# Rescheduling of the last batch: engine choice, slot tables and the ordered tail of the final token block

A Trainium2 kernel in Tile, reviewed for correctness before it was run.

## The reference

~~~python
import numpy as np
import jax
import jax.numpy as jnp
def _softmax(x, axis=-1):
    return jax.nn.softmax(x, axis=axis)
def _gelu(x):
    return jax.nn.gelu(x, approximate=True)
def _silu(x):
    return jax.nn.silu(x)
def _sigmoid(x):
    return jax.nn.sigmoid(x)
def _layernorm(x, axis=-1, eps=1e-05):
    m = jnp.mean(x, axis=axis, keepdims=True)
    v = jnp.var(x, axis=axis, keepdims=True)
    return (x - m) / jnp.sqrt(v + eps)
def _scatter_add(tgt, idx, src, axis=0):
    return tgt.at[idx].add(src)
def _segment_sum(src, seg, n):
    return jax.ops.segment_sum(src, seg, n)
kernel_name = 'mk_adaln_d1_jaxref_r4_ba4b26'
def setup_inputs(seed: int=0):
    np.random.seed(seed)
    _w = jnp.asarray
    def _L0_attn_setup():
        import jax, jax.numpy as jnp
        import numpy as np
        NUM_HEADS = 16
        key = jax.random.key(seed)
        k1, k2, k3, k4 = jax.random.split(key, 4)
        B, N, D = (4, 512, 256)
        inputs = jax.random.normal(k1, (B, N, D), dtype=jnp.float32)
        w_in = jax.random.normal(k2, (3 * D, D), dtype=jnp.float32) * D ** (-0.5)
        w_out = jax.random.normal(k3, (D, D), dtype=jnp.float32) * D ** (-0.5)
        b_out = jax.random.normal(k4, (D,), dtype=jnp.float32) * 0.02
        return {'inputs': inputs, 'w_in': w_in, 'w_out': w_out, 'b_out': b_out}
    _L0_attn_in = _L0_attn_setup()
    def _L0_ffn_setup():
        import jax, jax.numpy as jnp
        import numpy as np
        DIM = 256
        def _reference_tuple_inner(x, W_r, W_k, W_v, mu_r, mu_k):
            B, T, C = x.shape
            x_prev = jnp.concatenate([jnp.zeros((B, 1, C), x.dtype), x[:, :-1, :]], axis=1)
            xr = mu_r * x + (1.0 - mu_r) * x_prev
            xk = mu_k * x + (1.0 - mu_k) * x_prev
            r = jax.nn.sigmoid(jnp.einsum('btc,dc->btd', xr, W_r))
            k = jnp.einsum('btc,dc->btd', xk, W_k)
            k_act = jnp.square(jax.nn.relu(k))
            out = r * jnp.einsum('btc,dc->btd', k_act, W_v)
            new_state = x[:, -1, :]
            return (out, new_state)
        key = jax.random.key(seed)
        ks = jax.random.split(key, 6)
        B, T, C = (8, 512, DIM)
        x = jax.random.normal(ks[0], (B, T, C), dtype=jnp.float32)
        s = 1.0 / np.sqrt(C)
        W_r = jax.random.uniform(ks[1], (C, C), jnp.float32, -s, s)
        W_k = jax.random.uniform(ks[2], (C, C), jnp.float32, -s, s)
        W_v = jax.random.uniform(ks[3], (C, C), jnp.float32, -s, s)
        mu_r = jax.random.uniform(ks[4], (C,), jnp.float32)
        mu_k = jax.random.uniform(ks[5], (C,), jnp.float32)
        return {'x': x, 'W_r': W_r, 'W_k': W_k, 'W_v': W_v, 'mu_r': mu_r, 'mu_k': mu_k}
    _L0_ffn_in = _L0_ffn_setup()
    _L0_c = _w((lambda *s: np.random.randn(*s).astype(np.float32) * 0.05)(8, 256))
    _L0_wmod = _w((lambda *s: np.random.randn(*s).astype(np.float32) * 0.05)(256, 6 * 256) * 256 ** (-0.5))
    _d = {'L0_attn_inputs': _L0_attn_in['inputs'], 'L0_attn_w_in': _L0_attn_in['w_in'], 'L0_attn_w_out': _L0_attn_in['w_out'], 'L0_attn_b_out': _L0_attn_in['b_out'], 'L0_ffn_W_r': _L0_ffn_in['W_r'], 'L0_ffn_W_k': _L0_ffn_in['W_k'], 'L0_ffn_W_v': _L0_ffn_in['W_v'], 'L0_ffn_mu_r': _L0_ffn_in['mu_r'], 'L0_ffn_mu_k': _L0_ffn_in['mu_k'], 'L0_c': _L0_c, 'L0_wmod': _L0_wmod}
    _x0 = _d['L0_attn_inputs']
    _d['L0_attn_inputs'] = jax.random.normal(jax.random.fold_in(jax.random.key(seed), 1), (8, 1024, 256), dtype=_x0.dtype)
    del _x0
    return _d
def reference(L0_attn_inputs, L0_attn_w_in, L0_attn_w_out, L0_attn_b_out, L0_ffn_W_r, L0_ffn_W_k, L0_ffn_W_v, L0_ffn_mu_r, L0_ffn_mu_k, L0_c, L0_wmod):
    def _L0_attn_ref(inputs, w_in, w_out, b_out):
        import jax, jax.numpy as jnp
        import numpy as np
        NUM_HEADS = 16
        B, N, D = inputs.shape
        H = NUM_HEADS
        Hd = D // H
        qkv = jnp.einsum('bnd,ed->bne', inputs, w_in)
        q, k, v = jnp.split(qkv, 3, axis=-1)
        q = q.reshape(B, N, H, Hd).transpose(0, 2, 1, 3)
        k = k.reshape(B, N, H, Hd).transpose(0, 2, 1, 3)
        v = v.reshape(B, N, H, Hd).transpose(0, 2, 1, 3)
        scores = jnp.einsum('bhqd,bhkd->bhqk', q, k) * Hd ** (-0.5)
        causal = jnp.triu(jnp.ones((N, N), dtype=bool), k=1)
        scores = jnp.where(causal, -jnp.inf, scores)
        attn = jax.nn.softmax(scores, axis=-1)
        out = jnp.einsum('bhqk,bhkd->bhqd', attn, v)
        out = out.transpose(0, 2, 1, 3).reshape(B, N, D)
        return jnp.einsum('bnd,ed->bne', out, w_out) + b_out
    def _L0_ffn_ref(x, W_r, W_k, W_v, mu_r, mu_k):
        import jax, jax.numpy as jnp
        import numpy as np
        DIM = 256
        def _reference_tuple_inner(x, W_r, W_k, W_v, mu_r, mu_k):
            B, T, C = x.shape
            x_prev = jnp.concatenate([jnp.zeros((B, 1, C), x.dtype), x[:, :-1, :]], axis=1)
            xr = mu_r * x + (1.0 - mu_r) * x_prev
            xk = mu_k * x + (1.0 - mu_k) * x_prev
            r = jax.nn.sigmoid(jnp.einsum('btc,dc->btd', xr, W_r))
            k = jnp.einsum('btc,dc->btd', xk, W_k)
            k_act = jnp.square(jax.nn.relu(k))
            out = r * jnp.einsum('btc,dc->btd', k_act, W_v)
            new_state = x[:, -1, :]
            return (out, new_state)
        return _reference_tuple_inner(x, W_r, W_k, W_v, mu_r, mu_k)[0]
    x = L0_attn_inputs
    mod = (_silu(L0_c) @ L0_wmod).reshape(L0_c.shape[0], 6, 1, -1)
    sa, ca, ga, sb, cb, gb = (mod[:, 0], mod[:, 1], mod[:, 2], mod[:, 3], mod[:, 4], mod[:, 5])
    ga = (2 * (ga >= 0) - 1) * jnp.maximum(jnp.abs(ga), 0.25)
    gb = (2 * (gb >= 0) - 1) * jnp.maximum(jnp.abs(gb), 0.25)
    h = _layernorm(x, axis=-1) * (1 + ca) + sa
    x = x + ga * _L0_attn_ref(h, L0_attn_w_in, L0_attn_w_out, L0_attn_b_out)
    h = _layernorm(x, axis=-1) * (1 + cb) + sb
    x = x + gb * _L0_ffn_ref(h, L0_ffn_W_r, L0_ffn_W_k, L0_ffn_W_v, L0_ffn_mu_r, L0_ffn_mu_k)
    return x
_drawn_inputs = setup_inputs
def setup_inputs(seed=0):
    import zlib
    import numpy as np
    out = dict(_drawn_inputs(seed))
    spreads = {}
    factors = {'L0_attn_b_out': 25.454,
     'L0_ffn_W_r': 8.0,
     'L0_ffn_W_k': 3.02,
     'L0_ffn_W_v': 2.769,
     'L0_ffn_mu_r': 8.0,
     'L0_ffn_mu_k': 5.006}
    for name, (base, spread) in spreads.items():
        noise = np.random.default_rng([zlib.crc32(name.encode()), seed]).standard_normal(out[name].shape)
        drawn = base * np.exp(spread * noise) if base else spread * noise
        out[name] = jnp.asarray(drawn.astype(out[name].dtype))
    for name, factor in factors.items():
        out[name] = (out[name] * factor).astype(out[name].dtype)
    return out
~~~

## The kernel before

This version passed the check below.

Parts that the change does not touch are left out, as marked.

~~~python
from contextlib import ExitStack
import concourse.bass as bass
import concourse.tile as tile
from concourse import mybir
from concourse.masks import make_identity
from concourse._compat import with_exitstack
F32 = mybir.dt.float32
AF = mybir.ActivationFunctionType
ALU = mybir.AluOpType
AX = mybir.AxisListType
PSUM = bass.MemoryType.PSUM
P = 128
B, N, D = 8, 1024, 256
H, HD = 16, 16
DC = D // P
CW = 512
NC = N // CW
NT = CW // P
HG = 4
NG = H // HG
ST = 32
SP = 8
EPS = 1e-5
SCALE = HD**-0.5
MASKED = -1e30
VW = H * (HD + 1) + ST - HD - 1
KEPT = 4
STEPS = {
# ... lines 29 to 39 left out
WHOLE = tuple(range(NT))
ORDER = ("a", "b", "c", "d", "e", *WHOLE)
ORDER_S = ("a", 0, "b", "e", "c", "d", 1, 2, 3)
FIRST, LAST = ("a", "f", "g"), ("e", "h", "i")
LAG = 9
PIECES = {0: NT, 1: 2 * NT}
GROUPS = {
# ... lines 47 to 51 left out
GROUPS_APART = {
# ... lines 53 to 74 left out
):
    nc = tc.nc
    const = ctx.enter_context(tc.tile_pool(name="const", bufs=1))
    sb = ctx.enter_context(tc.tile_pool(name="sb", bufs=1))
    dram = ctx.enter_context(tc.tile_pool(name="dram", bufs=1, space=bass.MemoryType.DRAM))
    ps_t = ctx.enter_context(tc.tile_pool(name="ps_t", bufs=4, space=PSUM))
    ps_s = ctx.enter_context(tc.tile_pool(name="ps_s", bufs=2, space=PSUM))
    def bank(name):
        return ps_t.tile([P, CW], F32, tag="t", name=name)
    late = [False]
    def bank_apart(name):
        if late[0]:
            return ps_s.tile([P, 2, CW], F32, tag="s", name=name)[:, 0, :]
# ... lines 88 to 91 left out
    class InOrder:
        def __init__(self, engine, always=False):
            self.engine, self.always = engine, always
        def __getattr__(self, name):
            f = getattr(self.engine, name)
            def g(*args, **kwargs):
                made = f(*args, **kwargs)
                if self.always or strict[0] or start[0]:
                    before = issued.get(id(self))
                    if before:
                        tc.add_manual_dep(
# ... lines 103 to 115 left out
    due = []
    def later(f, steps=1, urgent=False):
        if strict[0]:
            due.append((clock[0] + steps, not urgent, f))
# ... lines 120 to 126 left out
    A = {(b, c): {} for b in range(B) for c in range(NC)}
    G = [dict() for _ in range(B)]
    U = [dict() for _ in range(B * NG)]
    def tokens(ap, b, c):
        return ap[b, c * CW : (c + 1) * CW, :].rearrange("(t p) d -> p t d", p=P)
    def load_xa(b, c):
        place = dict(tag="xb", bufs=3) if (b, c) == (0, 1) else dict(tag="xa")
        A[b, c]["xa"] = sb.tile([P, NT, D], F32, name=f"xa{b}_{c}", **place)
        sync.dma_start(A[b, c]["xa"], tokens(x, b, c))
    load_xa(0, 0)
    def load(ap, cols, name):
        t = const.tile([P, DC, cols], F32, tag=name, name=name)
# ... lines 139 to 142 left out
    for n, k in enumerate((0, 1, 3, 4)):
        wm.append(sb.tile([P, DC, D], F32, tag="w", bufs=8, name=f"wm{n}"))
# ... lines 145 to 149 left out
    for c in range(DC):
        padded.append(
            sb.tile([P, 2 * H, ST], F32, tag="mix", bufs=2, name=f"padded{c}")
# ... lines 153 to 166 left out
    wqk_sb = const.tile([P, DC, 2 * D], F32, tag="wqk_sb", name="wqk_sb")
    wv_sb = load(wv, D, "wv_sb")
    wgate = const.tile([P, DC, 2, D], F32, tag="wgate", name="wgate")
# ... lines 170 to 178 left out
    mus = const.tile([P, 2, DC], F32, tag="mus", name="mus")
    for n, mu in enumerate((mu_r, mu_k)):
        sync.dma_start(mus[:, n, :], mu.rearrange("(c p) -> p c", p=P))
    b_bc = const.tile([P, D], F32, tag="b_bc", name="b_bc")
    sync.dma_start(b_bc, b_out.partition_broadcast(P))
    ident = const.tile([P, P], F32, tag="ident", name="ident")
    make_identity(nc, ident)
    m_half = const.tile([P, NT], F32, tag="m_half", name="m_half")
    pool.memset(m_half, -0.5)
    q_of, k_of = [], []
    for u in range(KEPT):
        q_of.append(const.tile([P, N], F32, tag=f"q{u}", name=f"q{u}"))
        k_of.append(const.tile([P, N], F32, tag=f"k{u}", name=f"k{u}"))
    zero = const.tile([P, 1], F32, tag="zero", name="zero")
    one = const.tile([P, 1], F32, tag="one", name="one")
# ... lines 194 to 199 left out
    for n in range(2 * NC):
        v_of.append(const.tile([P, NT, VW], F32, tag=f"v{n}", name=f"v{n}"))
    padded_of = [
        [
            [
                dram.tile([NC, 2 * HG, ST, CW], F32, tag=f"pad{m}{n}{half}", name=f"pad{m}{n}{half}")
# ... lines 206 to 211 left out
    def clear_dram(m, half):
        for n, of in enumerate((q_of[3], k_of[3])):
            for c in range(NC):
                sync.dma_start(padded_of[m][n][half][c, :, HD:, :], of[:, :CW])
    def clear_v(n):
        to = v_of[n].rearrange("p t e -> p (t e)")
        act.copy(to, one.to_broadcast([P, NT * VW]))
    def strips(t):
        return t.rearrange("(j s) n -> j s n", s=ST)
# ... lines 221 to 224 left out
    modT = const.tile([P, 4, DC, B], F32, tag="modT", name="modT")
    sg = const.tile([P, DC, B], F32, tag="sg", name="sg")
    def modulation(n0):
        pm = bank(f"pm{n0}")
        for n in (n0, n0 + 1):
            for f in range(DC):
                at = ((n - n0) * DC + f) * B
                for c in range(DC):
                    pe.matmul(
                        pm[:, at : at + B],
                        wm[n][:, c, f * P : (f + 1) * P],
                        scT[:, c, :],
# ... lines 237 to 243 left out
    SHIFT_A, SCALE_A, SHIFT_B, SCALE_B = range(4)
    gates_of = dram.tile([B, 2 * D], F32, tag="gates", name="gates")
    def gates():
        pg = bank("pg")
        for c in range(DC):
            pe.matmul(
                pg[:B, :],
                scT[:, c, :],
# ... lines 252 to 255 left out
        both = sb.tile([B, 2, 2 * D], F32, tag="h", bufs=2, name="gates")
        sign, gate = both[:, 0, :], both[:, 1, :]
        act.activation(gate, pg[:B, :], AF.Abs)
        act.copy(sign, pg[:B, :])
        pool.tensor_scalar(sign, sign, 0.0, 2.0, ALU.is_ge, ALU.mult)
        pool.tensor_scalar_max(gate, gate, 0.25)
        pool.tensor_scalar_add(sign, sign, -1.0)
        pool.tensor_mul(gate, gate, sign)
        pool.tensor_scalar_mul(gate[:, D:], gate[:, D:], 0.5)
        later(lambda: sync.dma_start(gates_of, gate))
    def rows_of_gates(b):
        G[b]["gates"] = sb.tile([P, 2 * D], F32, tag="gates", name=f"gates{b}")
        sync.dma_start(G[b]["gates"], gates_of[b, :].partition_broadcast(P))
    def fold(b, n):
        gate = G[b]["gates"]
        name, of = (("wo", wo_sb), ("wv", wfv_sb))[n]
        G[b][name] = sb.tile([P, DC, D], F32, tag=f"{name}b", bufs=2, name=f"{name}b{b}")
        for c in range(DC):
            pool.tensor_mul(G[b][name][:, c, :], of[:, c, :], gate[:, n * D : (n + 1) * D])
        if n == 0:
            G[b]["bias"] = sb.tile([P, D], F32, tag="biasb", bufs=2, name=f"biasb{b}")
            pool.tensor_mul(G[b]["bias"], b_bc, gate[:, :D])
    def statistics(xt, S, tag, half):
        if half == 0:
            S["st"] = sb.tile([P, NT, 6], F32, tag="st", bufs=2, name=f"st{tag}")
            S["mv"] = sb.tile([P, NT, 2], F32, tag="mv", bufs=2, name=f"mv{tag}")
            S["rs"] = sb.tile([P, NT], F32, tag="rs", bufs=2, name=f"rs{tag}")
            S["away"] = sb.tile([P, NT], F32, tag="away", bufs=2, name=f"away{tag}")
        st, mv, rs = S["st"], S["mv"], S["rs"]
        for t in (2 * half, 2 * half + 1):
            dve.bn_stats(st[:, t, :], xt[:, t, :])
            dve.bn_aggr(mv[:, t, :], st[:, t, :])
        of = slice(2 * half, 2 * half + 2)
        dve.tensor_scalar_add(rs[:, of], mv[:, of, 1], EPS)
        pool.tensor_tensor(rs[:, of], rs[:, of], m_half[:, of], ALU.pow)
        away = S["away"][:, of]
        pool.tensor_mul(away, mv[:, of, 0], rs[:, of])
        pool.tensor_scalar_mul(away, away, -1.0)
    def normalise(xt, S, tag, half):
        if half == 0:
            S["h"] = sb.tile([P, NT, D], F32, tag="h", bufs=2, name=f"h{tag}")
        h, mv, rs = S["h"], S["mv"], S["rs"]
        for t in (2 * half, 2 * half + 1):
            if strict[0]:
                act.activation(
                    h[:, t, :],
                    xt[:, t, :],
                    AF.Identity,
                    bias=S["away"][:, t : t + 1],
                    scale=rs[:, t : t + 1],
                )
            else:
                dve.tensor_scalar(
                    h[:, t, :],
# ... lines 310 to 312 left out
                    ALU.subtract,
                    ALU.mult,
                )
    def transposed(h, to, b, d, shift, scale, name):
        pt = bank(name)
        for t in range(NT):
            pe.transpose(
                pt[:, t * P : (t + 1) * P], h[:, t, d * P : (d + 1) * P], ident
            )
        by, at = modT[:, scale, d, b : b + 1], modT[:, shift, d, b : b + 1]
        if d and shift == SHIFT_A:
            dve.tensor_scalar(to, pt, by, at, ALU.mult, ALU.add)
        else:
            act.activation(to, pt, AF.Identity, bias=at, scale=by)
    def rows(to, lhs, rhs, ts):
        for n, t in enumerate(ts):
            for d in range(DC):
                pe.matmul(
                    to[:, n * D : (n + 1) * D],
                    lhs[:, d, t * P : (t + 1) * P],
# ... lines 333 to 336 left out
    def prep(b, c):
        S = A[b, c]
# ... lines 339 to 347 left out
        def turn():
            S["hT"] = sb.tile([P, DC, CW], F32, tag="hT", bufs=2, name=f"hT{b}_{c}")
            for d in range(DC):
                name = f"pta{b}_{c}_{d}"
                transposed(S["h"], S["hT"][:, d, :], b, d, SHIFT_A, SCALE_A, name)
        def qk(n, half):
            pq = bank(f"pq{b}_{c}_{n}_{half}")
            at = n * D + half * P
            for d in range(DC):
                pe.matmul(
                    pq,
                    wqk_sb[:, d, at : at + P],
                    S["hT"][:, d, :],
                    start=(d == 0),
                    stop=(d == DC - 1),
                )
            w = sb.tile([P, CW], F32, tag="qk", bufs=2, name=f"qk{b}_{c}_{n}_{half}")
            if n == 0:
                act.mul(w, pq, SCALE)
            else:
                act.copy(w, pq)
            later(lambda: sync.dma_start(padded_of[b % 2][n][half][c, :, :HD, :], w))
        def v(t0):
            pv = bank(f"pv{b}_{c}_{t0}")
            rows(pv, S["hT"], wv_sb, (t0, t0 + 1))
            to = v_of[(b * NC + c) % (2 * NC)]
            act.copy(
                to[:, t0 : t0 + 2, : H * (HD + 1)].rearrange(
                    "p t (h e) -> p t h e", e=HD + 1
                )[:, :, :, :HD],
                pv.rearrange("p (t h e) -> p t h e", t=2, e=HD),
            )
        return dict(
            stats0=lambda: stats(0),
            stats1=lambda: stats(1),
            norm0=lambda: norm(0),
            norm1=lambda: norm(1),
            turn=turn,
            q0=lambda: qk(0, 0),
            k0=lambda: qk(1, 0),
# ... lines 388 to 392 left out
    def direct(c, n, g):
        pq = bank(f"pd{c}_{n}_{g}")
        for d in range(DC):
            pe.matmul(
                pq,
                padded[d][:, n * H + g * HG : n * H + (g + 1) * HG, :].rearrange("p h e -> p (h e)"),
# ... lines 399 to 403 left out
        if n == 0:
            act.mul(to, pq, SCALE)
        else:
            act.activation(to, pq, AF.Identity, bias=below)
    def to_chip(u):
        b, g = divmod(u, NG)
# ... lines 410 to 415 left out
    def maxima(u, k, half):
        V = U[u]
        q, kk = q_of[u % KEPT], k_of[u % KEPT]
        js = (2 * half, 2 * half + 1)
        pp = ps_s.tile([P, 2, CW], F32, tag="s", name=f"pp{u}_{k}_{half}")
        parts, at = [], 0
        for c, i, diagonal in STEPS[k]:
            if ("max", c) not in V:
                V["max", c] = sb.tile(
# ... lines 425 to 465 left out
    def join(u, c):
        V = U[u]
# ... lines 468 to 470 left out
    def subtract(u, c):
        V = U[u]
# ... lines 473 to 478 left out
        row = sb.tile([HG, CW], F32, tag="mrow", name=f"mrow{u}_{c}")
# ... lines 480 to 491 left out
    def weights(u, k, half):
        diagonal = STEPS[k][0][2]
        V = U[u]
        q, kk = q_of[u % KEPT], k_of[u % KEPT]
        js = (2 * half, 2 * half + 1)
        pw = [ps_t.tile([P, CW], F32, tag="t", name=f"pw{u}_{k}_{j}") for j in js]
# ... lines 498 to 511 left out
        def exponentials():
            w = sb.tile([P, 2, CW], F32, tag="w", bufs=8, name=f"w{u}_{k}_{half}")
# ... lines 514 to 532 left out
    def attend(u, k):
        c, steps, _ = groups_of(u)[k]
        V = U[u]
# ... lines 536 to 551 left out
        if ("o", c) not in V:
            V["o", c] = sb.tile([P, CW], F32, tag="o", bufs=3, name=f"o{u}_{c}")
            act.copy(V["o", c], po)
        elif strict[0]:
            more = sb.tile([P, CW], F32, tag="more", bufs=2, name=f"more{u}_{k}")
# ... lines 557 to 560 left out
    def gather(u, c):
        V = U[u]
        b, g = divmod(u, NG)
        S = A[b, c]
        if g == 0:
            S["oT"] = sb.tile([P, DC, CW], F32, tag=f"oT{c}", bufs=2, name=f"oT{b}_{c}")
        if g % 2 == 0:
            S["od"] = dram.tile([2 * HG, ST, CW], F32, tag="od", bufs=4, name=f"od{u}_{c}")
# ... lines 569 to 574 left out
    def turn_sums(u, c):
# ... lines 576 to 579 left out
        inv = sb.tile([P, NT, HG], F32, tag="few", bufs=2, name=f"inv{u}_{c}")
        dve.reciprocal(inv, pt.rearrange("p (t j s) -> p t j s", t=NT, s=ST)[:, :, :, HD])
        wide = sb.tile([P, NT, HG, ST], F32, tag="over", bufs=2, name=f"wide{u}_{c}")
# ... lines 583 to 608 left out
    def spread_sums(b, c, d):
        S = A[b, c]
        S["few", d] = sb.tile([2 * HG * SP, CW // SP], F32, tag="few", bufs=2, name=f"few{b}_{c}_{d}")
# ... lines 612 to 615 left out
    def write_over(b, c, d):
        S = A[b, c]
        over = dram.tile([2 * HG, CW], F32, tag="over", bufs=4, name=f"over{b}_{c}_{d}")
        sync.dma_start(over.rearrange("h (s q) -> (h s) q", s=SP), S["few", d])
        S["overs", d] = over
    def read_over(b, c, d):
        S = A[b, c]
        S["over", d] = sb.tile([P, CW], F32, tag="over", bufs=2, name=f"ov{b}_{c}_{d}")
        sync.dma_start(
            S["over", d],
            S["overs", d].unsqueeze(1).to_broadcast([2 * HG, HD, CW]),
        )
    def divide(b, c, d):
        S = A[b, c]
        pool.tensor_mul(S["oT"][:, d, :], S["oT"][:, d, :], S["over", d])
    def post(b, c):
        S = A[b, c]
        before = {}
        def load_xb():
            S["x"] = sb.tile([P, NT, D], F32, tag="xb", bufs=3, name=f"xb{b}_{c}")
            sync.dma_start(S["x"], tokens(x, b, c))
        def bias():
            for t in range(NT):
                pool.tensor_add(S["x"][:, t, :], S["x"][:, t, :], G[b]["bias"])
        def flat(t0):
            return S["x"][:, t0 : t0 + 2, :].rearrange("p t e -> p (t e)")
        def project(t0):
            py = bank_apart(f"py{b}_{c}_{t0}")
            rows(py, S["oT"], G[b]["wo"], (t0, t0 + 1))
            dve.tensor_add(flat(t0), flat(t0), py)
        def stats(half):
            statistics(S["x"], S, f"b{b}_{c}", half)
        def norm(half):
            normalise(S["x"], S, f"b{b}_{c}", half)
        def turn():
            S["h2T"] = sb.tile([P, DC, CW + 1], F32, tag="h2T", name=f"h2T{b}_{c}")
            if c == 0:
                pool.memset(S["h2T"][:, :, 0:1], 0.0)
            else:
                pool.tensor_copy(S["h2T"][:, :, 0:1], A[b, 0]["edge"])
            for d in range(DC):
                to = S["h2T"][:, d, 1:]
                transposed(S["h"], to, b, d, SHIFT_B, SCALE_B, f"ptb{b}_{c}_{d}")
        def mix():
            if c == 0:
                S["edge"] = sb.tile([P, DC, 1], F32, tag="edge", name=f"edge{b}")
                pool.tensor_copy(S["edge"], S["h2T"][:, :, CW:])
            S["step"] = sb.tile([P, DC, CW], F32, tag="step", name=f"step{b}_{c}")
            S["mix"] = sb.tile([P, DC, CW], F32, tag="mix", bufs=2, name=f"mix{b}_{c}")
            for d in range(DC):
                pool.tensor_sub(
                    S["step"][:, d, :], S["h2T"][:, d, 1:], S["h2T"][:, d, :CW]
                )
        def mixed(n, d):
            dve.scalar_tensor_tensor(
                (S["mix"], S["step"])[n][:, d, :],
                S["step"][:, d, :],
                mus[:, n, d : d + 1],
                S["h2T"][:, d, :CW],
                ALU.mult,
                ALU.add,
            )
        def receptance(t0):
            pr = bank_apart(f"pr{b}_{c}_{t0}")
            rows(pr, S["mix"], wr_sb, (t0, t0 + 1))
            r = sb.tile([P, CW], F32, tag="r", bufs=2, name=f"r{b}_{c}_{t0}")
            act.activation(r, pr, AF.Tanh, scale=0.5)
            S["r", t0] = r
        def key(e):
            pk = bank_apart(f"pk{b}_{c}_{e}")
            for d in range(DC):
                pe.matmul(
                    pk,
                    wk_sb[:, d, e * P : (e + 1) * P],
                    S["step"][:, d, :],
                    start=(d == 0),
                    stop=(d == DC - 1),
                )
            if e == 0:
                S["ka"] = sb.tile([P, DC, CW], F32, tag="mix", bufs=2, name=f"ka{b}_{c}")
            ka = S["ka"][:, e, :]
            act.activation(ka, pk, AF.Relu)
            pool.tensor_mul(ka, ka, ka)
        def multiplied(t0):
            S["pv", t0] = pv = bank_apart(f"pkv{b}_{c}_{t0}")
            rows(pv, S["ka"], G[b]["wv"], (t0, t0 + 1))
        def valued(t0):
            r, pv = S["r", t0], S["pv", t0]
            dve.scalar_tensor_tensor(r, r, 1.0, pv, ALU.add, ALU.mult)
            pool.tensor_add(flat(t0), flat(t0), r)
            if t0:
                later(lambda: sync.dma_start(tokens(out, b, c), S["x"]))
        def tail(other):
            def both(f):
                f(0)
                f(1)
            def columns(half):
                return slice(half * CW // 2, (half + 1) * CW // 2)
            both(lambda half: project(2 * half))
            other["multiplied0"]()
            st = sb.tile([P, NT, 6], F32, tag="st", bufs=2, name="st_last")
            mv = sb.tile([P, NT, 2], F32, tag="mv", bufs=2, name="mv_last")
            rs = sb.tile([P, NT], F32, tag="rs", bufs=2, name="rs_last")
            h = sb.tile([P, NT, D], F32, tag="h", bufs=2, name="h_last")
            def normal(half):
                ts = (2 * half, 2 * half + 1)
                for t in ts:
                    dve.bn_stats(st[:, t, :], S["x"][:, t, :])
                    dve.bn_aggr(mv[:, t, :], st[:, t, :])
                of = slice(2 * half, 2 * half + 2)
                dve.tensor_scalar_add(rs[:, of], mv[:, of, 1], EPS)
                pool.tensor_tensor(rs[:, of], rs[:, of], m_half[:, of], ALU.pow)
                if half:
                    pool.tensor_mul(away, mv[:, of, 0], rs[:, of])
                    pool.tensor_scalar_mul(away, away, -1.0)
                for n, t in enumerate(ts):
                    if half:
                        act.activation(
                            h[:, t, :],
                            S["x"][:, t, :],
                            AF.Identity,
                            bias=away[:, n : n + 1],
                            scale=rs[:, t : t + 1],
                        )
                        continue
                    dve.tensor_scalar(
                        h[:, t, :],
                        S["x"][:, t, :],
                        mv[:, t, 0:1],
                        rs[:, t : t + 1],
                        ALU.subtract,
                        ALU.mult,
                    )
            away = sb.tile([P, 2], F32, tag="away", bufs=2, name="away_last")
            both(normal)
            h2T = sb.tile([P, DC, CW + 1], F32, tag="h2T", name="h2T_last")
            pool.tensor_copy(h2T[:, :, 0:1], A[b, 0]["edge"])
            def turned(half):
                pt = bank(f"pt_last{half}")
                for d in range(DC):
                    for n in range(2):
                        pe.transpose(
                            pt[:, (d * 2 + n) * P : (d * 2 + n + 1) * P],
                            h[:, 2 * half + n, d * P : (d + 1) * P],
                            ident,
                        )
                for d in range(DC):
                    act.activation(
                        h2T[:, d, 1 + half * CW // 2 : 1 + (half + 1) * CW // 2],
                        pt[:, d * CW // 2 : (d + 1) * CW // 2],
                        AF.Identity,
                        bias=modT[:, SHIFT_B, d, b : b + 1],
                        scale=modT[:, SCALE_B, d, b : b + 1],
                    )
            turned(0)
            other["multiplied2"]()
            turned(1)
            step = sb.tile([P, DC, CW], F32, tag="step", name="step_last")
            S["mix"] = sb.tile([P, DC, CW], F32, tag="mix", bufs=2, name="mix_last")
            def mixed_half(half):
                of = columns(half)
                for d in range(DC):
                    dve.tensor_sub(
                        step[:, d, of],
                        h2T[:, d, 1 + half * CW // 2 : 1 + (half + 1) * CW // 2],
                        h2T[:, d, of],
                    )
                for n in range(2):
                    for d in range(DC):
                        dve.scalar_tensor_tensor(
                            (S["mix"], step)[n][:, d, of],
                            step[:, d, of],
                            mus[:, n, d : d + 1],
                            h2T[:, d, of],
                            ALU.mult,
                            ALU.add,
                        )
            both(mixed_half)
            other["valued0"](), other["valued2"]()
            S["ka"] = sb.tile([P, DC, CW], F32, tag="mix", bufs=2, name="ka_last")
            def keys(half):
                of = columns(half)
                pk = bank(f"pk_last{half}").rearrange("p (e n) -> p e n", e=DC)
                for e in range(DC):
                    for d in range(DC):
                        pe.matmul(
                            pk[:, e, :],
                            wk_sb[:, d, e * P : (e + 1) * P],
                            step[:, d, of],
                            start=(d == 0),
                            stop=(d == DC - 1),
                        )
                ka = S["ka"][:, :, of]
                act.activation(ka, pk, AF.Relu)
                dve.tensor_mul(ka, ka, ka)
            both(lambda half: (receptance(2 * half), keys(half)))
            def values(half):
                t0 = 2 * half
                pv = bank(f"pkv_last{half}")
                rows(pv, S["ka"], G[b]["wv"], (t0, t0 + 1))
                r = S["r", t0]
                dve.scalar_tensor_tensor(r, r, 1.0, pv, ALU.add, ALU.mult)
                dve.tensor_add(flat(t0), flat(t0), r)
                (sync, act)[half].dma_start(
                    tokens(out, b, c)[:, t0 : t0 + 2, :], S["x"][:, t0 : t0 + 2, :]
                )
            both(values)
        return dict(
            load=load_xb,
            bias=bias,
            project0=lambda: project(0),
            project2=lambda: project(2),
            stats0=lambda: stats(0),
            stats1=lambda: stats(1),
            norm0=lambda: norm(0),
            norm1=lambda: norm(1),
            turn=turn,
            mix=mix,
            mixed00=lambda: mixed(0, 0),
            mixed01=lambda: mixed(0, 1),
            mixed10=lambda: mixed(1, 0),
            mixed11=lambda: mixed(1, 1),
            receptance0=lambda: receptance(0),
            receptance2=lambda: receptance(2),
            key0=lambda: key(0),
            key1=lambda: key(1),
            multiplied0=lambda: multiplied(0),
            multiplied2=lambda: multiplied(2),
            valued0=lambda: valued(0),
            valued2=lambda: valued(2),
            value0=lambda: (multiplied(0), valued(0)),
            value2=lambda: (multiplied(2), valued(2)),
            tail=tail,
        )
    soon = []
    def step(T, T1, S, now, fill):
        alone = not (T and S)
        if not S and not late[0]:
            late[0] = True
        clock[0] = now
        transfers()
        parts = []
        for half in range(2):
            if T:
                parts.append((half, weights(*T, half)))
            if S:
                parts.append((half, maxima(*S, half if alone else 1 - half)))
        for half in range(1 if alone else 2):
            some = [p for at, p in parts if alone or at == half]
            for m in range(2):
                for products, _ in some:
                    products(m)
            for _, after in some:
                after()
        while soon and soon[0][0] <= now:
            soon.pop(0)[1]()
        for f in fill:
            f()
        if not S and not fill:
            pt = bank_apart(f"heat{now}")
            for n in range(5):
                pe.transpose(pt[:, :P], ident, ident)
        if T1 and T1[1] in groups_of(T1[0]):
            finish(T1, now)
        if S:
            u = S[0]
            for c, _, _ in STEPS[S[1]]:
                left[u, c] = left.get((u, c), PIECES[c]) - 1
                if left[u, c] == 0:
                    join(u, c)
                    soon.append((now + 1, lambda c=c: subtract(u, c)))
        soon.sort(key=lambda z: z[0])
    def finish(T, now):
        u, k = T
        attend(u, k)
        c, _, ends = groups_of(u)[k]
        if ends:
            b, g = divmod(u, NG)
            if u >= B * NG - 2:
                soon.append((now + 1, lambda: turn_sums(u, c)))
                soon.append((now + 2, lambda: gather_last(u, c)))
                return
            soon.append((now + 1, lambda: gather(u, c)))
            if g % 2:
                for n, f in enumerate((spread_sums, invert, write_over, read_over)):
                    soon.append((now + 2 + n, lambda f=f: f(b, c, g // 2)))
                soon.append((now + 7, lambda: divide(b, c, g // 2)))
    left = {}
    n_fill = NG * len(ORDER)
    y, z = B * NG - 2, B * NG - 1
    units = [(u, k) for u in range(y) for k in ORDER]
    units_s = [(u, k) for u in range(y) for k in (ORDER_S if u else ORDER)]
    order_s = [
        *units_s,
# ... lines 910 to 922 left out
    POST = """
    -12 x.load; -6 x.bias; 6 x.project0; 7 x.stats0; 7 y.load; 8 x.project2; 9 x.stats1; 9 x.norm0;
    10 x.norm1; 10 y.bias; 11 x.turn; 12 x.mix; 13 x.mixed00; 13 x.mixed01; 15 x.mixed10;
    15 y.project0; 16 y.stats0; 17 y.norm0; 17 y.project2; 17 x.mixed11; 18 y.stats1;
    19 x.receptance0; 19 y.norm1; 20 y.turn; 20 x.receptance2; 20 x.key0; 21 y.mix; 22 x.key1;
    22 y.mixed00; 22 y.mixed01; 24 x.value0; 24 y.mixed10; 25 y.mixed11; 26 x.value2;
    28 y.receptance0; 29 y.receptance2; 29 y.key0; 31 y.key1; 33 y.value0; 35 y.value2
    """
    POST_LAST = """
    -12 x.load; -6 x.bias; 4 x.project0; 6 x.project2; 7 x.stats0; 7 y.load; 8 x.stats1; 8 y.bias;
    9 x.norm0; 9 y.project0; 10 x.norm1; 10 x.turn; 11 x.mix; 11 y.project2; 12 x.mixed00;
    12 y.stats0; 13 x.mixed01; 13 x.mixed10; 13 x.receptance0; 14 x.mixed11; 15 x.receptance2;
    15 y.stats1; 16 y.norm0; 17 x.key0; 17 y.norm1; 18 x.key1; 18 y.turn; 19 y.mix; 20 x.value0;
    20 y.mixed00; 21 y.mixed01; 21 y.mixed10; 22 x.value2; 22 y.mixed11; 22 y.receptance0;
    23 y.receptance2; 24 y.key0; 25 y.key1; 26 y.value0; 27 y.value2
    """
    PREP = """
    -9 m.stats0; -8 m.stats1; -6 m.norm0; -4 m.norm1; -3 m.turn; -2 n.stats0; 0 n.stats1; 1 m.q0;
    2 n.norm0; 2 m.k0; 2 m.v0; 4 n.norm1; 4 m.v2; 4 m.q1; 6 n.turn; 10 m.k1; 11 n.q0; 11 n.k0;
    13 n.q1; 13 n.k1; 22 n.v0; 31 n.v2
    """
    GATES = "16 rows; 26 fold0; 34 fold1"
    START = """
    0 n.turn; 4 m.q1; 5 m.k1; 6 n.q1; 7 n.k1; 8 m.v0; 10 m.v2; 11 n.v0; 13 n.v2
    """
    PREP_FIRST = """
    6 m.stats0; 7 m.stats1; 8 m.norm0; 9 m.norm1; 10 m.turn; 11 m.q0; 11 n.stats0; 11 m.k0;
    12 n.stats1; 13 n.norm0; 14 n.norm1; 15 n.turn; 15 n.q0; 17 n.k0; 19 m.v0; 20 m.v2; 20 m.q1;
    22 m.k1; 22 n.q1; 24 n.k1; 26 n.v0; 28 n.v2
    """
    END = """
    16 x.load; 18 x.bias; 26 y.load; 28 x.project0; 28 y.bias; 29 x.project2; 30 x.stats0;
    30 x.stats1; 31 x.norm0; 32 x.norm1; 32 x.turn; 33 x.mix; 34 x.mixed00; 34 x.mixed01;
    34 x.mixed10; 34 x.mixed11; 35 x.receptance0; 36 x.receptance2
    """
    def place(table, at, **of):
        for item in table.split(";"):
            n, name = item.split()
            whose, _, what = name.rpartition(".")
            f = of[whose][what] if whose else of[what]
            (early if what.startswith("norm") else slots)[at + int(n)].append(f)
    first, second = prep(0, 0), prep(0, 1)
    place(START, 0, m=first, n=second)
    for n, of in (
        (0, (0, 0, 1)),
        (1, (1, 0, 0)),
# ... lines 969 to 972 left out
    ):
        slots[n].append(lambda of=of: direct(*of))
    slots[3].append(lambda: compact())
    for n, m, half in ((1, 0, 1), (4, 1, 0), (6, 1, 1), (8, 0, 0)):
# ... lines 977 to 981 left out
    for u in range(2, B * NG):
        n = max((u - 3) * len(ORDER) + LAG + 1, LAG + u)
        if u >= NG and u % NG == 0:
            n += len(ORDER)
        slots[n].append(lambda u=u: to_chip(u))
    ready = {}
    for b in range(B):
        at = LAG + b * n_fill
        ready[b] = post(b, 0), post(b, 1)
        if b:
            place(POST if b < B - 1 else POST_LAST, at, x=ready[b - 1][0], y=ready[b - 1][1])
        if b < B - 1:
            place(PREP if b else PREP_FIRST, at, m=prep(b + 1, 0), n=prep(b + 1, 1))
        place(
            GATES,
            at if b < B - 1 else at - LAG,
            rows=lambda b=b: rows_of_gates(b),
            fold0=lambda b=b: fold(b, 0),
            fold1=lambda b=b: fold(b, 1),
        )
    place(END, at, x=ready[b][0], y=ready[b][1])
    mask = const.tile([P, CW], F32, tag="mask", name="mask")
    pool.memset(mask, 0.0)
    pool.affine_select(
        out=mask,
        in_=mask,
        pattern=[[-1, CW]],
# ... lines 1009 to 1013 left out
    below = const.tile([P, 1], F32, tag="below", name="below")
    def warm(count, name):
        pt = bank(name)
        for n in range(count):
            pe.matmul(pt[:, :P], ident, ident, start=True, stop=True)
    def compact():
        for c in range(DC):
            act.copy(
                wqk_sb[:, c, :].rearrange("p (h e) -> p h e", e=HD), padded[c][:, :, :HD]
            )
    start[0] = True
    dve.tensor_reduce(
        below, ident.rearrange("p (j m s) -> p j m s", m=2, s=HD)[:, :, 1, :], AX.XY, ALU.add
    )
    clear_strips(3)
    warm(18, "warm0")
    act.activation(sg, scT, AF.Tanh, scale=0.5)
    dve.tensor_scalar(sg, sg, 1.0, 0.5, ALU.add, ALU.mult)
    dve.tensor_mul(scT, scT, sg)
    for n in range(2):
        clear_v(n)
    first["stats0"](), first["stats1"]()
    first["norm0"](), first["norm1"]()
    modulation(0)
    first["turn"]()
    direct(0, 0, 0), direct(0, 1, 0)
    for f in ("stats0", "stats1", "norm0", "norm1"):
        second[f]()
    start[0] = False
    strict[0] = True
    for now, f in enumerate(e + f for e, f in zip(early, slots)):
        step(
            order_t[now - LAG] if now >= LAG else None,
            order_t[now - LAG - 1] if now > LAG else None,
            order_s[now] if now < len(order_s) else None,
            now,
            f,
        )
    strict[0] = False
    finish(order_t[-1], len(slots))
    for n, f in ((1, "key0"), (2, "key1")):
        soon.append((len(slots) + n, ready[B - 1][0][f]))
    soon.sort(key=lambda z: z[0])
    strict[0] = True
    while soon or due:
        clock[0] += 1
        transfers()
        while soon and soon[0][0] <= clock[0]:
            soon.pop(0)[1]()
    strict[0] = False
    ready[B - 1][1]["tail"](ready[B - 1][0])
def kernel(
    L0_attn_inputs,
# ... lines 1067 to 1076 left out
):
# ... lines 1078 to 1083 left out
    given = {
        "x": L0_attn_inputs,
        "wqk": qk.reshape(2 * H * ST, D).T,
        "wv": w_in[2 * D :].T,
        "wo": np.asarray(L0_attn_w_out).T,
        "b_out": L0_attn_b_out,
# ... lines 1090 to 1096 left out
    }
    nc = bacc.Bacc("TRN2", target_bir_lowering=False, num_devices=1)
    arrays, args = {}, []
    for name, a in given.items():
        a = np.ascontiguousarray(a)
        arrays[f"in_{name}"] = a
        args.append(
            nc.dram_tensor(
# ... lines 1105 to 1107 left out
    args.append(nc.dram_tensor("out_0", (B, N, D), F32, kind="ExternalOutput").ap())
# ... lines 1109 to 1113 left out
~~~

## The change

The change shortens the end of the kernel, where attention is finished and only the last feed-forward blocks remain. In the late phase it moves normalisation and half of the modulated transposes from ScalarE to VectorE, and it spreads the last slot tables so that matmuls keep TensorE warm. The tail for the final block is rewritten as one explicit sequence under `start[0] = True`. In it the two halves are interleaved, the other block's value products fill gaps, and the last output is stored in smaller pieces.

~~~diff
--- before.py
+++ after.py
@@ -295,9 +295,9 @@
         if half == 0:
             S["h"] = sb.tile([P, NT, D], F32, tag="h", bufs=2, name=f"h{tag}")
         h, mv, rs = S["h"], S["mv"], S["rs"]
         for t in (2 * half, 2 * half + 1):
-            if strict[0]:
+            if strict[0] and not late[0]:
                 act.activation(
                     h[:, t, :],
                     xt[:, t, :],
                     AF.Identity,
@@ -319,9 +319,9 @@
             pe.transpose(
                 pt[:, t * P : (t + 1) * P], h[:, t, d * P : (d + 1) * P], ident
             )
         by, at = modT[:, scale, d, b : b + 1], modT[:, shift, d, b : b + 1]
-        if d and shift == SHIFT_A:
+        if d and (shift == SHIFT_A or late[0]):
             dve.tensor_scalar(to, pt, by, at, ALU.mult, ALU.add)
         else:
             act.activation(to, pt, AF.Identity, bias=at, scale=by)
     def rows(to, lhs, rhs, ts):
@@ -705,32 +705,32 @@
             pool.tensor_add(flat(t0), flat(t0), r)
             if t0:
                 later(lambda: sync.dma_start(tokens(out, b, c), S["x"]))
         def tail(other):
-            def both(f):
-                f(0)
-                f(1)
             def columns(half):
                 return slice(half * CW // 2, (half + 1) * CW // 2)
-            both(lambda half: project(2 * half))
-            other["multiplied0"]()
             st = sb.tile([P, NT, 6], F32, tag="st", bufs=2, name="st_last")
             mv = sb.tile([P, NT, 2], F32, tag="mv", bufs=2, name="mv_last")
             rs = sb.tile([P, NT], F32, tag="rs", bufs=2, name="rs_last")
+            away = sb.tile([P, 2], F32, tag="away", bufs=2, name="away_last")
             h = sb.tile([P, NT, D], F32, tag="h", bufs=2, name="h_last")
+            h2T = sb.tile([P, DC, CW + 1], F32, tag="h2T", name="h2T_last")
+            step = sb.tile([P, DC, CW], F32, tag="step", name="step_last")
+            S["mix"] = sb.tile([P, DC, CW], F32, tag="mix", bufs=2, name="mix_last")
             def normal(half):
                 ts = (2 * half, 2 * half + 1)
                 for t in ts:
                     dve.bn_stats(st[:, t, :], S["x"][:, t, :])
                     dve.bn_aggr(mv[:, t, :], st[:, t, :])
                 of = slice(2 * half, 2 * half + 2)
                 dve.tensor_scalar_add(rs[:, of], mv[:, of, 1], EPS)
                 pool.tensor_tensor(rs[:, of], rs[:, of], m_half[:, of], ALU.pow)
-                if half:
+                if half == 0:
                     pool.tensor_mul(away, mv[:, of, 0], rs[:, of])
                     pool.tensor_scalar_mul(away, away, -1.0)
+                    pool.tensor_copy(h2T[:, :, 0:1], A[b, 0]["edge"])
                 for n, t in enumerate(ts):
-                    if half:
+                    if half == 0:
                         act.activation(
                             h[:, t, :],
                             S["x"][:, t, :],
                             AF.Identity,
@@ -745,12 +745,8 @@
                         rs[:, t : t + 1],
                         ALU.subtract,
                         ALU.mult,
                     )
-            away = sb.tile([P, 2], F32, tag="away", bufs=2, name="away_last")
-            both(normal)
-            h2T = sb.tile([P, DC, CW + 1], F32, tag="h2T", name="h2T_last")
-            pool.tensor_copy(h2T[:, :, 0:1], A[b, 0]["edge"])
             def turned(half):
                 pt = bank(f"pt_last{half}")
                 for d in range(DC):
                     for n in range(2):
@@ -766,34 +762,27 @@
                         AF.Identity,
                         bias=modT[:, SHIFT_B, d, b : b + 1],
                         scale=modT[:, SCALE_B, d, b : b + 1],
                     )
-            turned(0)
-            other["multiplied2"]()
-            turned(1)
-            step = sb.tile([P, DC, CW], F32, tag="step", name="step_last")
-            S["mix"] = sb.tile([P, DC, CW], F32, tag="mix", bufs=2, name="mix_last")
             def mixed_half(half):
                 of = columns(half)
+                def one(n, d):
+                    dve.scalar_tensor_tensor(
+                        (S["mix"], step)[n][:, d, of],
+                        step[:, d, of],
+                        mus[:, n, d : d + 1],
+                        h2T[:, d, of],
+                        ALU.mult,
+                        ALU.add,
+                    )
                 for d in range(DC):
                     dve.tensor_sub(
                         step[:, d, of],
                         h2T[:, d, 1 + half * CW // 2 : 1 + (half + 1) * CW // 2],
                         h2T[:, d, of],
                     )
-                for n in range(2):
-                    for d in range(DC):
-                        dve.scalar_tensor_tensor(
-                            (S["mix"], step)[n][:, d, of],
-                            step[:, d, of],
-                            mus[:, n, d : d + 1],
-                            h2T[:, d, of],
-                            ALU.mult,
-                            ALU.add,
-                        )
-            both(mixed_half)
-            other["valued0"](), other["valued2"]()
-            S["ka"] = sb.tile([P, DC, CW], F32, tag="mix", bufs=2, name="ka_last")
+                    one(0, d)
+                one(1, 0), one(1, 1)
             def keys(half):
                 of = columns(half)
                 pk = bank(f"pk_last{half}").rearrange("p (e n) -> p e n", e=DC)
                 for e in range(DC):
@@ -807,20 +796,42 @@
                         )
                 ka = S["ka"][:, :, of]
                 act.activation(ka, pk, AF.Relu)
                 dve.tensor_mul(ka, ka, ka)
-            both(lambda half: (receptance(2 * half), keys(half)))
             def values(half):
                 t0 = 2 * half
                 pv = bank(f"pkv_last{half}")
-                rows(pv, S["ka"], G[b]["wv"], (t0, t0 + 1))
                 r = S["r", t0]
-                dve.scalar_tensor_tensor(r, r, 1.0, pv, ALU.add, ALU.mult)
-                dve.tensor_add(flat(t0), flat(t0), r)
-                (sync, act)[half].dma_start(
-                    tokens(out, b, c)[:, t0 : t0 + 2, :], S["x"][:, t0 : t0 + 2, :]
-                )
-            both(values)
+                for ts in ((t0,), (t0 + 1,)) if half else ((t0, t0 + 1),):
+                    of = slice((ts[0] - t0) * D, (ts[-1] + 1 - t0) * D)
+                    rows(pv[:, of], S["ka"], G[b]["wv"], ts)
+                    xs = flat(t0)[:, of]
+                    dve.scalar_tensor_tensor(r[:, of], r[:, of], 1.0, pv[:, of], ALU.add, ALU.mult)
+                    dve.tensor_add(xs, xs, r[:, of])
+                    (act if ts[0] == NT - 1 else sync).dma_start(
+                        tokens(out, b, c)[:, ts[0] : ts[-1] + 1, :],
+                        S["x"][:, ts[0] : ts[-1] + 1, :],
+                    )
+            start[0] = True
+            project(0)
+            normal(0)
+            project(2)
+            normal(1)
+            other["multiplied0"]()
+            turned(0)
+            other["multiplied2"]()
+            turned(1)
+            late[0] = False
+            mixed_half(0)
+            mixed_half(1)
+            S["ka"] = sb.tile([P, DC, CW], F32, tag="mix", bufs=2, name="ka_last")
+            receptance(0)
+            keys(0)
+            other["valued0"](), other["valued2"]()
+            receptance(2)
+            keys(1)
+            values(0)
+            values(1)
         return dict(
             load=load_xb,
             bias=bias,
             project0=lambda: project(0),
@@ -847,8 +858,12 @@
             value2=lambda: (multiplied(2), valued(2)),
             tail=tail,
         )
     soon = []
+    def heat():
+        pt = bank_apart(f"heat{clock[0]}")
+        for n in range(5):
+            pe.transpose(pt[:, :P], ident, ident)
     def step(T, T1, S, now, fill):
         alone = not (T and S)
         if not S and not late[0]:
             late[0] = True
@@ -871,11 +886,9 @@
             soon.pop(0)[1]()
         for f in fill:
             f()
         if not S and not fill:
-            pt = bank_apart(f"heat{now}")
-            for n in range(5):
-                pe.transpose(pt[:, :P], ident, ident)
+            heat()
         if T1 and T1[1] in groups_of(T1[0]):
             finish(T1, now)
         if S:
             u = S[0]
@@ -930,12 +943,12 @@
     """
     POST_LAST = """
     -12 x.load; -6 x.bias; 4 x.project0; 6 x.project2; 7 x.stats0; 7 y.load; 8 x.stats1; 8 y.bias;
     9 x.norm0; 9 y.project0; 10 x.norm1; 10 x.turn; 11 x.mix; 11 y.project2; 12 x.mixed00;
-    12 y.stats0; 13 x.mixed01; 13 x.mixed10; 13 x.receptance0; 14 x.mixed11; 15 x.receptance2;
+    12 y.stats0; 13 x.mixed01; 13 x.mixed10; 14 x.mixed11; 14 x.receptance0; 15 x.receptance2;
     15 y.stats1; 16 y.norm0; 17 x.key0; 17 y.norm1; 18 x.key1; 18 y.turn; 19 y.mix; 20 x.value0;
     20 y.mixed00; 21 y.mixed01; 21 y.mixed10; 22 x.value2; 22 y.mixed11; 22 y.receptance0;
-    23 y.receptance2; 24 y.key0; 25 y.key1; 26 y.value0; 27 y.value2
+    23 y.receptance2; 26 y.key0; 30 y.key1; 31 y.value0; 33 y.value2
     """
     PREP = """
     -9 m.stats0; -8 m.stats1; -6 m.norm0; -4 m.norm1; -3 m.turn; -2 n.stats0; 0 n.stats1; 1 m.q0;
     2 n.norm0; 2 m.k0; 2 m.v0; 4 n.norm1; 4 m.v2; 4 m.q1; 6 n.turn; 10 m.k1; 11 n.q0; 11 n.k0;
@@ -950,11 +963,11 @@
     12 n.stats1; 13 n.norm0; 14 n.norm1; 15 n.turn; 15 n.q0; 17 n.k0; 19 m.v0; 20 m.v2; 20 m.q1;
     22 m.k1; 22 n.q1; 24 n.k1; 26 n.v0; 28 n.v2
     """
     END = """
-    16 x.load; 18 x.bias; 26 y.load; 28 x.project0; 28 y.bias; 29 x.project2; 30 x.stats0;
-    30 x.stats1; 31 x.norm0; 32 x.norm1; 32 x.turn; 33 x.mix; 34 x.mixed00; 34 x.mixed01;
-    34 x.mixed10; 34 x.mixed11; 35 x.receptance0; 36 x.receptance2
+    16 x.load; 18 x.bias; 26 y.load; 28 x.project0; 28 y.bias; 29 x.stats0; 29 x.project2;
+    30 x.stats1; 30 x.norm0; 31 x.norm1; 31 x.turn; 32 x.mix; 32 x.mixed00; 33 x.mixed01;
+    33 x.mixed10; 33 x.mixed11; 34 heat; 35 x.receptance0
     """
     def place(table, at, **of):
         for item in table.split(";"):
             n, name = item.split()
@@ -998,9 +1011,9 @@
             rows=lambda b=b: rows_of_gates(b),
             fold0=lambda b=b: fold(b, 0),
             fold1=lambda b=b: fold(b, 1),
         )
-    place(END, at, x=ready[b][0], y=ready[b][1])
+    place(END, at, x=ready[b][0], y=ready[b][1], heat=heat)
     mask = const.tile([P, CW], F32, tag="mask", name="mask")
     pool.memset(mask, 0.0)
     pool.affine_select(
         out=mask,
@@ -1050,9 +1063,9 @@
             f,
         )
     strict[0] = False
     finish(order_t[-1], len(slots))
-    for n, f in ((1, "key0"), (2, "key1")):
+    for n, f in ((1, "receptance2"), (2, "key0"), (2, "key1")):
         soon.append((len(slots) + n, ready[B - 1][0][f]))
     soon.sort(key=lambda z: z[0])
     strict[0] = True
     while soon or due:
~~~

## The check

The check is the build for the chip, then a run in the instruction-level simulator with its race detector on. The run must end, and the outputs must be finite and agree with the reference within bounds. The ways it can end:

A. it passes
B. a data race: two accesses to the same memory (SBUF, PSUM or DRAM) that nothing orders, a PSUM bank conflict among them
C. a semaphore race: a wait that different increments can meet, or an increment or clear that is not ordered with a wait and can change what the wait sees
D. deadlock or hang: instructions wait on each other for ever, whether the build finds the cycle, the simulator stops, or the run times out
E. NaN or inf turns up in an output or on the way
F. wrong values: finite, but they differ from the reference by more than the check allows
G. a read of memory that was never written or still holds another tile's data, or an access out of bounds
H. the build refuses the kernel: no space, an operand or instruction that the hardware rules do not allow, or a check of the builder such as low-precision accumulation
I. the chip stops the program with an error

## The review, before the run

**SBUF tag "r" in the tail (least trust).** `receptance` allocates `sb.tile([P, CW], F32, tag="r", bufs=2, ...)`, so two slots exist.

- Block (7,0) writes `r0` in `35 x.receptance0` and `r2` in the post-loop `receptance2`. Each lives until its own `valued`, whose last access is `pool.tensor_add(flat(t0), flat(t0), r)`.
- The old tail called `other["valued0"](), other["valued2"]()` before any `receptance`. The new tail runs `receptance(0)`, `keys(0)`, then `other["valued0"](), other["valued2"]()`.
- The tanh of `receptance(0)` is therefore the first write of a third "r" tile while both slots are held.

A wait on later code is not fatal by itself. `POST` already has `21 y.mix` writing the single "step" slot before `22 x.key1` has read the old tile, and that version passed.

Here `start[0] = True` chains each wrapped engine's instructions in code order:

1. ACT: the tanh of `receptance(0)` waits for an "r" slot, so for `valued0`'s Pool add.
2. That Pool add waits for DVE's `scalar_tensor_tensor(r, r, 1.0, pv, ...)` in `valued0`.
3. On DVE that instruction stands behind `dve.tensor_mul(ka, ka, ka)` of `keys(0)`.
4. That multiply waits for `act.activation(ka, pk, AF.Relu)`.
5. On ACT the Relu stands behind the tanh of step 1.

This closes a cycle. It needs both `act` and `dve` to be `InOrder` objects. Their construction lies in the omitted lines 103 to 115, but the start phase and the slot tables rely on that order. If either engine were unwrapped, the scheduler could delay the tanh or advance `valued0`, and the code would pass.

**PSUM.**
- `project(0)` and `project(2)` take the two `ps_s` slots and are evacuated by DVE adds. `multiplied0` and `multiplied2` reuse them and hold them until `valued`.
- `late[0] = False` sends the tail's `receptance` away from `ps_s`, so no third `ps_s` tile is needed. The `ps_t` tiles of `turned`, `receptance`, `keys` and `values` fit four slots and are consumed in order.
- In `values(1)` the second `rows(pv[:, of], ...)` shares a bank with the first half that DVE reads. Tile serialises same-bank accesses of two engines within one tile. Its start flag clears bits, not data, and the first group is already complete.

**Other reused SBUF tags.**
- "mix" (2): `mix_last` follows the reads by `receptance2`, and `ka_last` follows `multiplied2`. Moving the `tile()` call earlier changes nothing, because the slot comes at the first write.
- "step" (1): `step_last` follows `key1` of the other block. At slot 32, `x.mix` follows `30 y.key1`.
- "h2T" (1): the `edge` copy in `normal(0)` comes after block (7,0)'s `mixed` reads.
- "xb" (3): at slot 26 the live tiles are (6,1), (7,0) and (7,1). The store of (6,0) was queued after slot 22.
- "r" in the main loop: `31 y.value0` and `33 y.value2` precede `35 x.receptance0`.

**Layouts and indices.**
- `away` is `[P, 2]`, is written for `half == 0` and is read as `away[:, n : n + 1]`. The second half uses `mv` and `rs` on DVE.
- `values` slices `pv`, `r` and `flat(t0)` with the same `of`, `0:256` then `256:512`. The stores cover tokens 0 to 1, 2 and 3 once each.
- `mixed_half` computes `one(0, d)` before `one(1, d)` overwrites `step`.
- `heat` has no dot, so `place` finds `of["heat"]`. Slot 34 is non-empty, so `step` does not add a second one.

**Tables.** `stats0` follows `project0`, `stats1` follows `project2`, and each norm runs at least one step after its statistics. `receptance2` at +1 precedes `key0` and `key1` at +2, and both come before the tail.

**Numerics.** `(x - mean) * rs` and `rs * x + away` agree to fp32 rounding. The DVE modulation computes the same affine expression as ScalarE. Stores to `out` do not overlap.

Chances: A 0.14, B 0.01, C 0.01, D 0.79, E 0.005, F 0.015, G 0.01, H 0.015, I 0.005.

Forecast: D

## The result

The version deadlocked.

~~~text
DeadlockException: Deadlock detected!
Tile r7_1_0_14502 (needed by I-14503, InstActivation from kernel.py::98) is waiting for a slot of tag 'r' of pool 'sb' (bufs=2); all of that tag's slots are held by r7_0_0_14304, r7_0_2_14398.
If the tiles on a line above must be live at the same time, raise bufs= for their tag or give some of them another tag.
  line 1122, in kernel: with tile.TileContext(nc) as tc:
~~~

## The repair

A later version passed the same check. Against the failing version:

~~~diff
--- before.py
+++ after.py
@@ -672,19 +672,23 @@
                 S["step"][:, d, :],
                 mus[:, n, d : d + 1],
                 S["h2T"][:, d, :CW],
                 ALU.mult,
                 ALU.add,
             )
         def receptance(t0):
             pr = bank_apart(f"pr{b}_{c}_{t0}")
             rows(pr, S["mix"], wr_sb, (t0, t0 + 1))
-            r = sb.tile([P, CW], F32, tag="r", bufs=2, name=f"r{b}_{c}_{t0}")
+            name = f"r{b}_{c}_{t0}"
+            if (b, c) == (B - 1, NC - 1):
+                r = sb.tile([P, 2, CW], F32, tag="w", bufs=8, name=name)[:, 0, :]
+            else:
+                r = sb.tile([P, CW], F32, tag="r", bufs=2, name=name)
             act.activation(r, pr, AF.Tanh, scale=0.5)
             S["r", t0] = r
         def key(e):
             pk = bank_apart(f"pk{b}_{c}_{e}")
             for d in range(DC):
                 pe.matmul(
                     pk,
                     wk_sb[:, d, e * P : (e + 1) * P],
                     S["step"][:, d, :],
~~~

## Why

**The fault.** Two places in the change act together: the new call order at the end of `tail`, and `start[0] = True` before it.

`receptance` allocates `r = sb.tile([P, CW], F32, tag="r", bufs=2, ...)`, so the tag has two slots. When `tail` starts, both are full. Block (7, 0) wrote `r7_0_0` in `35 x.receptance0` and `r7_0_2` in the `receptance2` added after the slot loop. Each tile is held until the last line of `valued` that reads it, `pool.tensor_add(flat(t0), flat(t0), r)`.

The failing code order is:

1. `receptance(0)`. Its tanh is the first write of a third tile, `r7_1_0`. This is the waiter.
2. `keys(0)`: matmuls, then `act.activation(ka, pk, AF.Relu)`, then `dve.tensor_mul(ka, ka, ka)`.
3. `other["valued0"](), other["valued2"]()`. These hold the last uses of `r7_0_0` and `r7_0_2`, so the holders are released later in the code than the waiter.

The earlier version called the two `valued` steps before any `receptance` in the tail, so its third tile waited only for older code.

A wait on later code can still resolve if the later instructions may go first. Here `start[0] = True` makes `InOrder` tie each instruction to the previous one on its engine. That closes a cycle:

- The tanh waits for `valued0` to release a slot.
- `valued0` begins with a DVE `scalar_tensor_tensor`, which must follow the `tensor_mul` of `keys(0)`.
- That multiply needs the Relu.
- The Relu must follow the tanh on ACT.

The message agrees. The waiter is `r7_1_0_14502`, needed by an `InstActivation`, and the holders are `r7_0_0_14304` and `r7_0_2_14398`. Counting from `class InOrder` at line 92, `kernel.py::98` is `made = f(*args, **kwargs)`, so the tanh did go through the in-order wrapper.

**The repair.** One change cures it. For `(b, c) == (B - 1, NC - 1)`, `receptance` takes its tile from tag "w" with `bufs=8` and uses `[:, 0, :]`. Only `tail` calls `receptance` for that block, since `END` gives `y` only a load and a bias.

- In the lines shown, tag "w" otherwise holds the modulation weights `wm` and the attention weights. Their readers come before `tail` in the code, so the tanh now waits only on older work.
- Tag "r" keeps two tiles for block (7, 0), which fit in two slots.
- The tile has the same shape, `[P, 2, CW]`, as the attention weights, so the slots of "w" do not grow.

This removes the cycle rather than hiding it: the tanh no longer needs anything that stands behind it. The `else` branch is the old allocation unchanged.

The repair leaves alone the move of normalisation and transposes to DVE, the slot tables, `heat`, the split stores in `values`, the `late[0] = False` line and the early `tile()` calls. None of these needed fixing to pass.

**Not settled.** The tool names the waiter and the holders, not the whole cycle. The construction of the wrappers is among the omitted lines; an engine built with `always=True` would be held in code order even without `start[0]`. The leg through DVE is inferred: if DVE could reorder there, nothing in the code shown would keep `valued0` from running and freeing a slot. Two other cures follow from the same argument but were not run: moving the `valued` calls back before `receptance(0)`, or `bufs=3` on tag "r" if space allows. With three slots, `receptance(2)` would reuse one freed by `valued0`, which precedes it.

## On a chip

The build stops, so no program reaches a chip. If these waits were emitted as they stand, ACT and DVE would wait on each other for ever, and the Trainium skill's page "Debugging Trainium Hangs" lists an unsatisfiable set of dependencies as a cause of hangs. That the waits form such a cycle rests on the code and the tool's message; nothing was run on a chip.

## The review in hindsight

The review named the fault and its letter. The deciding step was to compare the two slots of tag "r" with the new order of `receptance(0)`, `keys(0)` and `valued0`, and then not to stop at the slot count. It observed that a wait on later code had passed before, in `21 y.mix` against `22 x.key1`, and asked what prevented the later code from running first here. Following `start[0] = True` through ACT and DVE gave the cycle.

The review left open whether `act` and `dve` are wrapped, because their construction is among the omitted lines. The message settles this for `act` through line 98; for `dve` it remains an inference. No step in the review's argument is contradicted by the result.

## What to carry to other kernels

When calls are reordered, count for each tag the tiles still live at the first write of every new tile, and check that the last use which frees a slot comes earlier in the code. If it comes later, follow the chain of each engine whose order is forced: a slot wait that the scheduler might have resolved becomes a cycle when the releasing instruction stands behind the waiter through another engine. Here the tile was moved to a tag whose earlier tiles have their last uses earlier in the code and whose slots were already large enough, which removed the cycle without giving up the new order; the same count of live tiles has to be made for the new tag.
